# A change to a kernel

A Trainium2 kernel in raw Bass. Each change is traced through the code before it is run; then its result is given, and at the end why.

## The inputs

From the reference program:

~~~python
kernel_name = 'mk_cond_resid_d4_seqx_r8_958dd9'
~~~

The reference program's inputs, by name, type and shape:

~~~text
x: float32 [128, 32, 256]
itok_B_1_198: int32 [128]
itok_Bx257_0_4111: int32 [128, 257]
itok_B_37_3939: int32 [128]
itok_B_0_6: int32 [128]
itok_B_0_7: int32 [128]
fside_8xS_0: float32 [8, 32]
L0_cond_weights: float32 [200, 32, 32]
L1_cond_Wq: float32 [256, 256]
L1_cond_Wk: float32 [128, 256]
L1_cond_Wv: float32 [128, 256]
L1_cond_Wo: float32 [256, 256]
L1_cond_q_norm_scale: float32 [32]
L1_cond_k_norm_scale: float32 [32]
L1_cond_k_blocks: float32 [4112, 4, 16, 32]
L1_cond_v_blocks: float32 [4112, 4, 16, 32]
L2_cond_W: float32 [256, 256]
L2_cond_A: float32 [8, 16, 256]
L2_cond_Bm: float32 [8, 256, 16]
L2_cond_scalings: float32 [8]
L3_cond_weights: float32 [8, 32, 32]
~~~

## The kernel

This version passes the check below. Parts that the changes do not touch are left out, as marked.

~~~python
import numpy as np
import concourse.bass as bass
from concourse import mybir
from contextlib import ExitStack
F32 = mybir.dt.float32
I32 = mybir.dt.int32
ALU = mybir.AluOpType
ACT = mybir.ActivationFunctionType
AX = mybir.AxisListType
P = 128
B, T, D = 128, 32, 256
ROWS = B * T
BPT = P // T
TILES = ROWS // P
G, GSZ, HD = 4, 2, 32
# ... lines 16 to 18 left out
BLK = 16
# ... lines 20 to 27 left out
WS = 3
NW = B * WS
RS = 11
RSP = 12
KEYS = RS * BLK
KC = KEYS // 2
PH = 4
# ... lines 35 to 40 left out
RANK = 16
NAD = P // RANK
# ... lines 43 to 56 left out
def build(nc, a):
    ctx = ExitStack()
    with ctx:
        def sb(name, shape, dt=F32):
            return ctx.enter_context(nc.sbuf_tensor(name, shape, dt))
        def sem(name):
            return ctx.enter_context(nc.semaphore(name))
# ... lines 64 to 73 left out
        writer_keys = dram("writer_keys", [NW])
        block_rows = dram("block_rows", [NW * BLK, 2 * KV])
        block_rows_by_b = block_rows.rearrange("(b j o) e -> j b (o e)", j=WS, o=BLK)
# ... lines 77 to 81 left out
        k_slots = dram("k_slots", [2, B * RSP], I32)
        v_slots = dram("v_slots", [2, B * G * RSP], I32)
        ident = sb("ident", [P, P])
# ... lines 85 to 89 left out
        head_scale = sb("head_scale", [P, G])
# ... lines 91 to 103 left out
        slot_idx = sb("slot_idx", [P, PH, 2 * 3 + 2 * RSP], I32)
        slot_now = sb("slot_now", [P, 2 * 3 + 2 * RSP], I32)
# ... lines 106 to 108 left out
        w_idx = sb("w_idx", [P, WS], I32)
        idx_cols = sb("idx_cols", [P, 4], I32)
        arena = sb("arena", [P, 25600])
        rows_all = arena[:, 0:12288].rearrange("p (j e) -> p j e", j=WS)
        rows_kv = arena[:, 0:12288].rearrange("p (j o n e) -> p j n o e", j=WS, o=BLK, n=2)
        blk_k = arena[:, 12288:18432].rearrange("p (j e) -> p j e", j=WS)
        blk_v = arena[:, 18432:24576].rearrange("p (j e) -> p j e", j=WS)
        k_raw = arena[:, 0:6144].rearrange("p (u g o d) -> p u g o d", u=3, g=G, o=BLK)
        v_raw = arena[:, 6144:11776]
# ... lines 118 to 132 stand in the diff
        hot_w = small[:, 544:544 + NBLK]
        iota_row = small[:, 816:816 + NBLK]
        wkey_bc = small[:, 1088:1088 + NW]
        order_bc = small[:, 1472:1472 + NW]
        scrap = small[:, 1856:1856 + NW]
        m_bc = small[:, 2240:2240 + B]
        tmp_bc = small[:, 2368:2368 + B]
        read_blk = small[:, 2496:2496 + RSP]
        read_w = small[:, 2512:2512 + RSP]
        wblk = small[:, 2528:2528 + WS]
        wkey = small[:, 2532:2532 + WS]
        own_w = small[:, 2540:2540 + WS]
        limits = small[:, 2544:2553].rearrange("p (n j) -> p n j", j=WS)
# ... lines 146 to 157 left out
        same_key = small[:, 2880:2880 + NW]
        later_key = small[:, 544:544 + NW]
        table_i = sb("table_i", [P, NBLK], I32)
        kv_bc_i = sb("kv_bc_i", [P, 2, B], I32)
        r_int = sb("r_int", [P, 2 * RSP + 2 * G * RSP], I32)
# ... lines 163 to 166 left out
        PAIRS = TILES // 2
# ... lines 168 to 177 left out
        qt = [cut(at, 512).rearrange("p (h r) -> p h r", h=GSZ) for at in (6656, 7168, 1024, 4096)]
# ... lines 179 to 201 left out
        q_bd = [q_area[:, 1024 * s:1024 * s + 1024].rearrange("p (b g n) -> p b g n", b=BPT, g=G) for s in range(2)]
        oT_ph = small[:, 0:GSZ * PROWS].rearrange("p (h r) -> p h r", h=GSZ)
        low = small[:, GSZ * PROWS:GSZ * PROWS + 512]
        bank = [ctx.enter_context(nc.psum_tensor(f"bank{i}", [P, 512], F32)) for i in range(8)]
        names = """weights_in qkv_in const_in table_in kv_in idx_in w0_gath w3_gath w0_eye w3_eye w0_out w3_out w0_in w3_in b3_in
            w0_clear w3_clear row_const tab_const pool_const ident_ready pool_step held wtr_done wtr_moved w_eye dve_pre
            angles_ready act_pre dve_tab keys_out keys_back xt_in0 xt_in1 xt_in2 xt_in3 l0_done x1_ready x1_out0 x1_out1
# ... lines 209 to 215 stand in the diff
            o_moved y_done y_moved lo_done lo_moved x3_done x3_moved l3_done l3_moved out_done0 out_done1""".split()
        S = {n: sem(n) for n in names}
        block = ctx.enter_context(nc.Block())
        def rounds(do, last):
            for r in range(last):
                do(r, r % 4, lambda lo, hi=99: lo <= r < hi)
# ... lines 222 to 228 left out
        wtr = []
        for c in range(2):
            for oc in range(2):
                wtr.append((wq_n[:, oc, c * P:c * P + P],
                            wqkv[:, c, 0:D].rearrange("p (h g d) -> p g h d", h=GSZ, g=G)[:, 2 * oc:2 * oc + 2], True))
            wtr.append((wk_n[:, c * P:c * P + P], wqkv[:, c, D:D + KV], False))
            wtr.append((wv_n[:, c * P:c * P + P], wqkv[:, c, D + KV:D + 2 * KV], False))
        for oc in range(2):
            for h in range(GSZ):
                wtr.append((wo_p[:, oc, h, :],
                            woT[:, h, oc * P:oc * P + P], False))
            for c in range(2):
                wtr.append((w_n[:, oc, c * P:c * P + P], wT[:, c, oc * P:oc * P + P], False))
            wtr.append((a_n[:, oc * P:oc * P + P], aT[:, oc, :], False))
# ... lines 243 to 249 stand in the diff
                             (kv_col[:, 0:1], a["itok_B_37_3939"].rearrange("(b o) -> b o", o=1))):
                sp.dma_start(dst, src).then_inc(S["table_in"], 16)
            lens = a["itok_B_37_3939"].rearrange("(o b) -> o b", o=1)
            sp.dma_start(kv_bc_i[:, 0, :], lens.broadcast_to([P, B])).then_inc(S["kv_in"], 16)
# ... lines 254 to 259 stand in the diff
                        sp.wait_ge(S["l0_done"], r - 3)
                    sp.dma_start(xt[s4], x_rows[PAIR * r:PAIR * r + PAIR, :].rearrange("(i p) d -> p i d", p=P)
                                 ).then_inc(S[f"xt_in{s4}"], 16)
                if on(3, PAIRS + 3):
                    here = r - 3
# ... lines 265 to 271 stand in the diff
                                     (bm_n[:, 0], a["L2_cond_Bm"].rearrange("n (c p) r -> c p n r", p=P)[0]),
                                     (bm_n[:, 1], a["L2_cond_Bm"].rearrange("n (c p) r -> c p n r", p=P)[1])):
                        sp.dma_start(dst, src).then_inc(S["weights_in"], 16)
            rounds(a1, PAIRS + 3)
            for s in range(2):
                sp.wait_ge(S[f"x1_out{s}"], 16 * (PAIRS // 2))
            def a2(r, s4, on):
                if on(0, PAIRS):
                    if on(4):
                        sp.wait_ge(S["q_done"], r - 3)
                    elif on(2):
                        sp.wait_ge(S["kv_done"], PAIRS)
                    sp.dma_start(x1q[s4], x1_T.rearrange("c p r -> p c r")[:, :, PAIR * r:PAIR * r + PAIR]
                                 ).then_inc(S[f"x1_in{s4}"], 16)
# ... lines 286 to 297 stand in the diff
                for j in range(BPT):
                    sp.dma_start(w3_bd[T * j:T * j + T, :, T * j:T * j + T],
                                 w3_by_b.rearrange("(i j) (t d) -> j t i d", j=BPT, d=T)[j][:, bass.ds(ph * 8, 8), :]
                                 ).then_inc(S["w3_in"], 16)
            def store(ph, i):
                sp.wait_ge(S["l3_moved"], 8 * ph + i + 1)
                sp.dma_start(out_rows[bass.ds(ph * PROWS + i * P, P), :], o_t[i % 2]).then_inc(S[f"out_done{i % 2}"], 16)
            def load_q(ph, half):
                sp.dma_start(qT_ph[:, :, half * UROWS:(half + 1) * UROWS],
                             q_T.rearrange("h p r -> p h r")[:, :, bass.ds(ph * PROWS + half * UROWS, UROWS)]).then_inc(S[f"q_in{half}"], 16)
            def load_x1(ph, half):
                sp.dma_start(xT_ph[:, :, half * UROWS:(half + 1) * UROWS],
                             x1_T.rearrange("c p r -> p c r")[:, :, bass.ds(ph * PROWS + half * UROWS, UROWS)]
                             ).then_inc(S[f"x1_unit{half}"], 16)
            def phase(ph, later, more):
                if later:
                    sp.wait_ge(S["x3_done"], 8 * ph - 4)
                load_x1(ph, 0)
                if later:
                    for i in range(4, 8):
                        store(ph - 1, i)
                    sp.wait_ge(S["x3_done"], 8 * ph)
                load_x1(ph, 1)
                if later:
                    sp.wait_ge(S["l3_done"], 8 * ph)
                else:
                    sp.wait_ge(S["w3_clear"], 1)
                load_w3(ph)
                if more:
                    sp.wait_ge(S["qbd_ready"], 8 * ph + 4)
# ... lines 328 to 330 left out
                if more:
                    sp.wait_ge(S["qbd_ready"], 8 * ph + 8)
# ... lines 333 to 339 left out
            for s in range(2):
                sp.wait_ge(S[f"out_done{s}"], 16 * PH * 4)
        @block.gpsimd
        def _(pool):
# ... lines 344 to 362 left out
            link(g.memset(ident[:, :], 0.0))
            link(g.affine_select(out=ident[:, :], in_=ident[:, :], compare_op=ALU.not_equal, fill=1.0, base=0,
                                 pattern=[[-1, P]], channel_multiplier=1))
            g.engine_nop().then_inc(S["ident_ready"], 1)
            g.iota(order_bc, pattern=[[1, WS], [WS, B]], base=1, channel_multiplier=0,
                   allow_small_or_imprecise_dtypes=True).then_inc(S["row_const"], 1)
            g.iota(own_w, pattern=[[1, WS]], base=1, channel_multiplier=WS,
                   allow_small_or_imprecise_dtypes=True).then_inc(S["row_const"], 1)
# ... lines 371 to 377 stand in the diff
            g.indirect_dma_start(gathered[:, 1, :], None, a["L3_cond_weights"].rearrange("s c d -> s (c d)"),
                                 bass.IndirectOffsetOnAxis(ap=idx_cols[:, 1:2], axis=0),
                                 bounds_check=7, oob_is_err=False).then_inc(S["w3_gath"], 16)
# ... lines 381 to 392 stand in the diff
                g.tensor_tensor(w_n[:, oc, oc * P:oc * P + P], w_n[:, oc, oc * P:oc * P + P], ident[:, :], op=ALU.add
                                ).then_inc(S["w_eye"], 1)
                for h in range(GSZ):
                    g.tensor_copy(wo_p[:, oc, h, :].rearrange("p (g d) -> p g d", g=G),
                                  wo_n[:, oc, :].rearrange("p (g h d) -> p g h d", g=G, h=GSZ)[:, :, h, :]).then_inc(S["w_eye"], 1)
            pool.wait_ge(S["w3_gath"], 32)
            for j in range(BPT):
                m = mask_wide[T * j:T * j + T, :]
                link(g.memset(m, 0.0))
                link(g.affine_select(out=m, in_=m, compare_op=ALU.is_ge, fill=NEG, base=OFFS,
                                     pattern=[[-1, KEYS + OFFS]], channel_multiplier=1))
# ... lines 404 to 410 stand in the diff
                for i in range(2):
                    g.indirect_dma_start(block_rows, bass.IndirectOffsetOnAxis(ap=row_idx[:, 2 * r + i:2 * r + i + 1], axis=0),
                                         kv_o[r][:, i, :], None, bounds_check=NW * BLK - 1, oob_is_err=False
                                         ).then_inc(S["rows_out"], 16)
                if r == 0:
                    link(g.memset(head_scale[:, :], SCALE))
                    link(g.affine_select(out=head_scale[:, :], in_=head_scale[:, :], compare_op=ALU.is_ge, fill=0.0, base=0,
                                         pattern=[[-T, BPT]], channel_multiplier=1))
                    link(g.affine_select(out=head_scale[:, :], in_=head_scale[:, :], compare_op=ALU.is_ge, fill=0.0, base=T - 1,
# ... lines 420 to 428 stand in the diff
                              rows_kv[:, j, 1, :, :].rearrange("p o (g d) -> p g o d", g=G)).then_inc(S["v_spread"], 1)
                pool.wait_ge(S["v_spread"], j + 1)
                pool.dma_start(merged_v.rearrange("(b j) e -> j b e", j=WS)[j], blk_v[:, j, :]).then_inc(S["merged_v_out"], 16)
            pool.wait_ge(S["slots_back"], 64)
            pool.wait_ge(S["k_spread"], WS)
            def gather(n, i):
                done = ("orig_in", "merged_in")[n]
                if i < 3:
                    g.indirect_dma_start(k_raw[:, i].rearrange("p g o d -> p (g o d)"), None, (k_by_block, merged_k)[n],
                                         bass.IndirectOffsetOnAxis(ap=slot_now[:, 3 * n + i:3 * n + i + 1], axis=0),
                                         bounds_check=(CACHE, NW)[n] - 1, oob_is_err=False).then_inc(S[done], 16)
                else:
                    r = i - 3
                    c = 6 + RSP * n + r
                    g.indirect_dma_start(v_raw[:, ROW_G * r:ROW_G * (r + 1)], None, (v_by_head, merged_v_by_head)[n],
                                         bass.IndirectOffsetOnAxis(ap=slot_now[:, c:c + 1], axis=0),
                                         bounds_check=(CACHE, NW)[n] * G - 1, oob_is_err=False).then_inc(S[done], 16)
            NG = 3 + RS
            g.tensor_copy(slot_now[:, :], slot_idx[:, 0, :]).then_inc(S["slots_now"], 1)
# ... lines 448 to 451 left out
            pool.wait_ge(S["merged_k_out"], 16 * WS)
            pool.wait_ge(S["merged_v_out"], 16 * WS)
            for i in range(NG):
                gather(1, i)
            pool.wait_ge(S["qtr_done"], PAIRS)
            def phase(ph, later, more):
                for b in range(PB + 1):
                    if b < PB:
# ... lines 460 to 464 left out
                        g.tensor_tensor(masks[b % 8], mask_wide[:, bass.ds(at, KEYS)],
                                        cols[:, 15:16].broadcast_to([P, KEYS]), op=ALU.add).then_inc(S["mask_ready"], 1)
# ... lines 467 to 487 left out
        def _(pe):
# ... lines 489 to 491 left out
            for n in range(NQKV):
                if n >= 4:
                    pe.wait_ge(S["wtr_moved"], n - 3)
                nc.tensor.transpose(bank[n % 4][:, 0:P], wtr[n][0], ident[:, :]).then_inc(S["wtr_done"], 1)
            pe.wait_ge(S["wtr_moved"], NQKV)
            pe.wait_ge(S["w0_in"], 16 * 2 * BPT)
            def a1(r, s4, on):
                s = s4 % 2
                if on(0, PAIRS):
                    if on(2):
                        pe.wait_ge(S["x1_ready"], r - 1)
                    pe.wait_ge(S[f"xt_in{s4}"], 16 + 4 * (r - s4))
                    for i in range(2):
                        for c in range(2):
                            last = mm(bank[s][:, c * PAIR + i * P:c * PAIR + i * P + P], xt[s4][:, i, c * P:c * P + P],
                                      w0_bd[r // 8][:, (2 * r + i) % 16, :], start=True, stop=True)
                    last.then_inc(S["l0_done"], 1)
                if on(1, PAIRS + 1):
                    pe.wait_ge(S["x1_ready"], r)
# ... lines 511 to 513 left out
                    for i in range(2):
                        for c in range(2):
                            last = mm(bank[2 + (r - 1) % 4][:, i * 256:i * 256 + 256], x1t[1 - s][:, c, i * P:i * P + P],
                                      wqkv[:, c, D:2 * D], start=c == 0, stop=c == 1)
                    last.then_inc(S["kv_done"], 1)
# ... lines 519 to 532 stand in the diff
                    pe.wait_ge(S[f"x1_in{s4}"], 16 + 4 * (r - s4))
                    if on(4):
                        pe.wait_ge(S["dve_q"], 5 * (r - 4) + 2)
                    else:
                        pe.wait_ge(S["dve_a"], 5 * (PAIRS - 4 + r) + 2)
                        pe.wait_ge(S["v_copied"], PAIRS - 3 + r)
                    for i in range(2):
                        for c in range(2):
                            last = mm(bank[2 + s4][:, i * 256:i * 256 + 256], x1q[s4][:, c, i * P:i * P + P],
                                      wqkv[:, c, 0:D], start=c == 0, stop=c == 1)
                    last.then_inc(S["q_done"], 1)
                if on(2, PAIRS + 2):
                    pe.wait_ge(S["q_ready"], r - 1)
# ... lines 546 to 551 stand in the diff
                            last = nc.tensor.transpose(bank[6 + s][:, h * PAIR + i * P:h * PAIR + i * P + P],
                                                       q_o[s][:, i, h * P:h * P + P], ident[:, :])
                    last.then_inc(S["qtr_done"], 1)
            rounds(a2, PAIRS + 2)
            def finish(w, piece, first):
# ... lines 557 to 559 left out
                if what == "y":
# ... lines 561 to 565 left out
                    for h in range(GSZ):
                        last = mm(bank[5 + q][:, :], woT[:, h, q * P:q * P + P], oT_ph[:, h, r0:r0 + UROWS],
                                  start=h == 0, stop=h == GSZ - 1)
                    last.then_inc(S["y_done"], 1)
                elif what == "lo":
                    pe.wait_ge(S["y_moved"], 2 * unit + 2)
                    for c in range(2):
                        last = mm(bank[5][:, :], aT[:, c, :], xT_ph[:, c, r0:r0 + UROWS], start=c == 0, stop=c == 1)
                    last.then_inc(S["lo_done"], 1)
                elif what == "x3":
# ... lines 576 to 581 left out
                    mm(bank[6][:, 0:D], low[:, q * P:q * P + P], bT[:, :], start=False, stop=True).then_inc(S["x3_done"], 1)
                else:
                    pe.wait_ge(S["x3_moved"], 4 * unit + q + 1)
                    pe.wait_ge(S["w3_in"], 16 * BPT * turn)
                    if q or not first:
                        pe.wait_ge(S["l3_moved"], 4 * unit + q)
                    mm(bank[7][:, 0:D], w3_bd[:, 4 * half + q, :], x3[q % 2], start=True, stop=True).then_inc(S["l3_done"], 1)
# ... lines 589 to 599 left out
            def phase(ph, later, more):
# ... lines 601 to 603 left out
                for step in range(STEPS):
                    b = step
                    if b < PB:
                        if b % BPT == 0:
                            pe.wait_ge(S["qbd_ready"], 8 * ph + b // BPT + 1)
# ... lines 609 to 666 left out
        def _(dve):
# ... lines 668 to 693 left out
            v.tensor_scalar(wkey[:, 2:3], wkey[:, 2:3], -1.0, None, ALU.add).then_inc(S["dve_tab"], 1)
# ... lines 695 to 720 left out
            dve.wait_ge(S["keys_back"], 16)
# ... lines 722 to 740 left out
            dve.wait_ge(S["key_step"], 4 * WS + 1)
# ... lines 742 to 773 left out
            def rotate_heads(heads, table, at, chain):
                v.tensor_tensor(by_head(rot_c, heads), by_head(nrm, heads),
                                table[:, 0, at, :][:, :, None, :].broadcast_to([P, 2, heads, HD]), op=ALU.mult).then_inc(S[chain], 1)
# ... lines 777 to 781 left out
            def a1(r, s4, on):
                s = s4 % 2
                if on(1, PAIRS + 1):
                    dve.wait_ge(S["sq_done"], r)
                    v.reduce_sum(ssum[1 - s][:, 0:2 * G], sq[1 - s][:, 0:2 * KV].rearrange("p (h d) -> p h d", d=HD), axis=AX.X
                                 ).then_inc(S["ms_done"], 1)
                if on(2, PAIRS + 2):
# ... lines 789 to 792 left out
                    v.reciprocal(rstd[s][:, 0:2 * G], rtmp[s][:, 0:2 * G]).then_inc(S["dve_a"], 1)
                if r == 2:
                    dve.wait_ge(S["idx_turned"], 1)
                    for j in range(BPT):
                        v.tensor_copy(row_idx[T * j:T * j + T, :], bank[7][0:T, j:B:BPT]).then_inc(S["idx_ready"], 1)
# ... lines 798 to 800 left out
                if on(2, PAIRS + 2):
                    dve.wait_ge(S["dve_a"], base + 1)
                    ps = bank[2 + (s4 - 2) % 4][:, :].rearrange("p (i h d) -> p i h d", i=2, d=HD)
                    scale_heads(ps[:, :, 0:G, :], G, rstd[s][:, 0:2 * G], "dve_a")
                    dve.wait_ge(S["dve_a"], base + 2)
                    rotate_heads(G, tables, slice(2 * r - 4, 2 * r - 2), "dve_a")
                if on(6):
                    match_step(r - 6)
# ... lines 809 to 815 stand in the diff
            link(v.tensor_scalar(idx_cols[:, 3:4], kv_col[:, 1:2], 4, None, ALU.logical_shift_right))
            link(v.tensor_copy(cols[:, 2:3], idx_cols[:, 3:4]))
            link(v.tensor_scalar(adapt[:, :], n_idx_bc[:, :], cols[:, 2:3], cols[:, 0:1], ALU.is_equal, ALU.mult))
# ... lines 819 to 822 left out
            for n, t in enumerate((r_a, r_b)):
                link(v.tensor_copy(r_int[:, RSP * n:RSP * n + RSP].rearrange("p (q u) -> p q u", u=3),
                                   t.rearrange("p (u q) -> p q u", u=3)))
                for g in range(G):
                    link(v.tensor_scalar(r_int[:, 24 + 48 * n + RSP * g:24 + 48 * n + RSP * g + RSP], t, float(G), float(g),
                                         ALU.mult, ALU.add))
            v.engine_nop().then_inc(S["dve_tab"], 1)
            def a2(r, s4, on):
                s = s4 % 2
                if on(1, PAIRS + 1):
                    dve.wait_ge(S["qsq_done"], r)
                    v.reduce_sum(ssum[1 - s][:, 0:2 * H], sq[1 - s].rearrange("p (h d) -> p h d", d=HD), axis=AX.X
                                 ).then_inc(S["qms_done"], 1)
                if on(2, PAIRS + 2):
                    base = 5 * (r - 2)
                    dve.wait_ge(S["qsqrt_done"], r - 1)
                    if on(3):
                        dve.wait_ge(S["q_ready"], r - 2)
                    else:
                        dve.wait_ge(S["rows_ready"], PAIRS)
                    v.reciprocal(rstd[s], rtmp[s]).then_inc(S["dve_q"], 1)
                    dve.wait_ge(S["dve_q"], base + 1)
                    ps = bank[2 + (s4 - 2) % 4][:, :].rearrange("p (i h d) -> p i h d", i=2, d=HD)
                    scale_heads(ps, H, rstd[s], "dve_q")
                    dve.wait_ge(S["dve_q"], base + 2)
                    rotate_heads(H, q_tables, slice(2 * r - 4, 2 * r - 2), "dve_q")
                    dve.wait_ge(S["dve_q"], base + 5)
                    if on(4):
                        dve.wait_ge(S["qtr_done"], r - 3)
                    v.tensor_tensor(q_o[s].rearrange("p i n -> p (i n)"), rot_c, rot_s, op=ALU.add).then_inc(S["q_ready"], 1)
# ... lines 853 to 879 left out
            def move_keys(ph, u, later):
# ... lines 881 to 883 left out
                for o4 in (1, 3):
                    n = 4 * u + o4
                    dve.wait_ge(S["ktr_done"], 12 * ph + n + 1)
                    v.tensor_copy(
                        kT[:, :, u * 64:u * 64 + 16 * q].rearrange("p b (r o) -> p b r o", o=BLK)[:, :, :, 4 * o4:4 * o4 + 4],
                        bank[n % 2][:, :].rearrange("p (o b r) -> p b r o", o=4, r=4)[:, :, 0:q, :]).then_inc(S["ktr_moved1"], 1)
            def expand(ph, q4):
                if q4 % 4 == 0:
                    dve.wait_ge(S[f"q_in{q4 // 4}"], 16 * (ph + 1))
                if q4 >= 2:
                    dve.wait_ge(S["s_done"], ph * PB + BPT * (q4 - 1))
# ... lines 895 to 900 left out
            def phase(ph, later, more):
                for step in range(STEPS + 1):
# ... lines 903 to 939 left out
                    if b >= 0 and b % 8 == 7:
# ... lines 941 to 944 left out
                        v.tensor_copy(oT_ph[:, :, 256 * i8:256 * i8 + 256].rearrange("p h (b t) -> p b h t", b=8),
                                      bank[4][:, :].rearrange("p (b h t) -> p b h t", b=8, h=GSZ)).then_inc(S["o_moved"], 1)
# ... lines 947 to 967 left out
        def _(act):
            s_ = nc.scalar
            for n, name in enumerate(("itok_B_1_198", "itok_B_0_7")):
                act.dma_start(idx_cols[:, n:n + 1], a[name].rearrange("(b o) -> b o", o=1)).then_inc(S["idx_in"], 16)
            ones = lambda n: a[n].rearrange("(o d) -> o d", o=1)
            act.dma_start(gain[:, 0, :], ones("L1_cond_q_norm_scale").broadcast_to([P, HD])).then_inc(S["const_in"], 16)
            act.dma_start(gain[:, 1, :], ones("L1_cond_k_norm_scale").broadcast_to([P, HD])).then_inc(S["const_in"], 16)
            act.dma_start(n_idx_bc[:, :], ones("itok_B_0_6").broadcast_to([P, B])).then_inc(S["const_in"], 16)
            act.dma_start(cols[:, 0:1], a["L2_cond_scalings"].rearrange("(n o) -> n o", o=1)[:, None, :].broadcast_to([NAD, RANK, 1])
                          ).then_inc(S["const_in"], 16)
            act.wait_ge(S["w0_gath"], 16)
# ... lines 979 to 994 stand in the diff
            for half in range(2):
                s_.activation(tables[:, 0, :, 16 * half:16 * half + 16], turn_c, ACT.Sin).then_inc(S["act_pre"], 1)
# ... lines 997 to 1003 stand in the diff
                    s_.activation(dst, src, ACT.Copy).then_inc(S["wtr_moved"], 1)
            for n in range(NQKV):
                move_weight(n)
            act.wait_ge(S["w3_gath"], 32)
            s_.activation(gathered[:, 1, 0::T + 1], gathered[:, 1, 0::T + 1], ACT.Identity, bias=1.0).then_inc(S["w3_eye"], 1)
            act.wait_ge(S["w3_eye"], 1)
            act.dma_start(w3_by_b, gathered[:, 1, :]).then_inc(S["w3_out"], 16)
            act.dma_start(b3_by_b, gathered_b).then_inc(S["w3_out"], 16)
            def a1(r, s4, on):
                s = s4 % 2
# ... lines 1014 to 1020 stand in the diff
                        act.wait_ge(S["dve_a"], 5 * (r - 4) + 1)
                    s_.activation(rtmp[s][:, 0:2 * G], ssum[s][:, 0:2 * G], ACT.Sqrt, scale=1.0 / HD, bias=eps_t[:, 0:1]
                                  ).then_inc(S["sqrt_done"], 1)
                if on(0, PAIRS):
# ... lines 1025 to 1028 left out
                    elif on(0, 1):
                        act.wait_ge(S["w3_out"], 32)
                    s_.activation(x1t[s].rearrange("p c r -> p (c r)"), bank[s][:, :], ACT.Copy).then_inc(S["x1_ready"], 1)
                if on(1, PAIRS + 1):
                    act.wait_ge(S["kv_done"], r)
                    if on(3):
                        act.wait_ge(S["ms_done"], r - 2)
# ... lines 1036 to 1057 stand in the diff
                              rows_kv[:, j, 0, :, :].rearrange("p o (g d) -> p g o d", g=G), ACT.Copy).then_inc(S["k_spread"], 1)
                act.wait_ge(S["k_spread"], j + 1)
# ... lines 1060 to 1069 stand in the diff
                    act.wait_ge(S["qms_done"], r - 1)
                    if on(4):
                        act.wait_ge(S["dve_q"], 5 * (r - 4) + 1)
                    else:
                        act.wait_ge(S["dve_a"], 5 * PAIRS)
                    s_.activation(rtmp[s], ssum[s], ACT.Sqrt, scale=1.0 / HD, bias=eps_t[:, 0:1]).then_inc(S["qsqrt_done"], 1)
                if on(0, PAIRS):
                    act.wait_ge(S["q_done"], r + 1)
                    if on(2):
                        act.wait_ge(S["qms_done"], r - 1)
# ... lines 1080 to 1092 stand in the diff
                what, q = piece
                if what == "x3":
                    act.wait_ge(S["x3_done"], 4 * unit + q + 1)
                    if q > 1 or not first:
                        act.wait_ge(S["l3_done"], 4 * unit + q - 1)
                    s_.activation(x3[q % 2], bank[6][:, 0:D], ACT.Copy).then_inc(S["x3_moved"], 1)
                elif what == "l3":
# ... lines 1100 to 1102 left out
                    s_.activation(o_t[q % 2], bank[7][:, 0:D], ACT.Identity, bias=b3_all[:, bass.ds(q0 + q, 1)]
                                  ).then_inc(S["l3_moved"], 1)
            def sort_keys(ph, u, later):
# ... lines 1106 to 1111 left out
                s_.activation(k_perm[u % 2][1].rearrange("p o (g d) -> p o g d", g=G),
                     k_raw[:, u, :, 8:16, :].rearrange("p g o d -> p o g d"), ACT.Copy).then_inc(S["k_sorted0"], 1)
            def move_keys(ph, u, later):
# ... lines 1115 to 1117 left out
                for o4 in (0, 2):
                    n = 4 * u + o4
                    act.wait_ge(S["ktr_done"], 12 * ph + n + 1)
                    s_.activation(
                        kT[:, :, u * 64:u * 64 + 16 * q].rearrange("p b (r o) -> p b r o", o=BLK)[:, :, :, 4 * o4:4 * o4 + 4],
                        bank[n % 2][:, :].rearrange("p (o b r) -> p b r o", o=4, r=4)[:, :, 0:q, :], ACT.Copy).then_inc(S["ktr_moved0"], 1)
            def phase(ph, later, more):
                for step in range(STEPS + 1):
# ... lines 1126 to 1129 left out
                    if step < len(VTR):
                        for n in range(sum(VTR[:step]), sum(VTR[:step + 1])):
                            if n % 2 == 0:
# ... lines 1133 to 1136 left out
                                s_.activation(vK[0:KC, c, 4 * d4:4 * d4 + 4, :].rearrange("p d n -> p (d n)"), bank[2 + n % 3][0:KC, :],
                                              ACT.Copy).then_inc(S["vtr_moved0"], 1)
# ... lines 1139 to 1148 left out
                    if 0 <= b < PB:
# ... lines 1150 to 1154 left out
                        s_.activation(pT[b % 2][0:KC, :], bank[2 + b % 2][0:KC, :], ACT.Copy).then_inc(S["pt_moved"], 1)
# ... lines 1156 to 1187 left out
~~~

## The check

Each version is built for the chip and then run in the instruction-level simulator with its race detector on. The run must end, and the outputs must be finite and agree with the reference within bounds. A version can fail by a data race, a semaphore race, a deadlock, NaN or inf, wrong values, a read of memory that it has not written, or a refusal by the build. The simulator fills memory that was never written with NaN and refuses most reads of bytes that still belong to an earlier tile.

## Change 1, to the kernel above

~~~diff
--- before.py
+++ after.py
@@ -118,15 +118,16 @@
         kT = arena[:, 11776:17408].rearrange("p (b k) -> p b k", b=PB)
         vK = arena[:, 17408:25600].rearrange("p (c d n) -> p c d n", c=2, d=HD)
         ring = sb("ring", [P, 8032])
-        stage = ring[:, 4608:7680]
+        stage = ring[:, 4608:5632]
         wq_n = stage[:, 0:512].rearrange("p (c n) -> p c n", c=2)
         wk_n = stage[:, 512:768]
         wv_n = stage[:, 768:1024]
-        wo_n = stage[:, 1024:1536].rearrange("p (c n) -> p c n", c=2)
-        w_n = stage[:, 1536:2048].rearrange("p (c n) -> p c n", c=2)
-        a_n = stage[:, 2048:2304]
-        wo_p = stage[:, 2560:3072].rearrange("p (c h n) -> p c h n", c=2, h=GSZ)
-        bm_n = stage[:, 2304:2560].rearrange("p (c n r) -> p c n r", c=2, n=NAD)
+        late = arena[:, 20480:22528]
+        wo_n = late[:, 0:512].rearrange("p (c n) -> p c n", c=2)
+        w_n = late[:, 512:1024].rearrange("p (c n) -> p c n", c=2)
+        a_n = late[:, 1024:1280]
+        wo_p = late[:, 1536:2048].rearrange("p (c h n) -> p c h n", c=2, h=GSZ)
+        bm_n = late[:, 1280:1536].rearrange("p (c n r) -> p c n r", c=2, n=NAD)
         small = sb("small", [P, 3264])
         table = small[:, 0:TP]
         hot_r = small[:, 272:272 + NBLK]
@@ -209,7 +210,7 @@
             kv_done sq_done ms_done sqrt_done v_copied dve_a rows_ready reader_step rows_out
             key_step idx_sent idx_turned idx_ready base_sorted base_out rows_in0 rows_in1 rows_in2 k_spread v_spread
             x1_in0 x1_in1 x1_in2 x1_in3 q_done qsq_done
-            qms_done qsqrt_done dve_q q_ready qtr_done qt_ready qt_out0 qt_out1 qt_out2 qt_out3 blk_in0 blk_in1 blk_in2
+            qms_done qsqrt_done dve_q q_ready qtr_done qt_ready qt_out0 qt_out1 qt_out2 qt_out3 blk_in0 blk_in2
             merged_k_out merged_v_out slots_out slots_back q_in0 q_in1 x1_unit0 x1_unit1
             orig_in merged_in slots_now k_sorted0 k_sorted1 ktr_done ktr_moved0 ktr_moved1 vtr_done vtr_moved0
             vtr_moved1 qbd_ready mask_ready s_done shifted_done exp_done inv_done norm_done pt_done pt_moved av_done
@@ -243,7 +244,9 @@
             wtr.append((bm_n[:, oc].rearrange("p n r -> p (n r)"), bT[:, oc * P:oc * P + P], False))
         NWT = len(wtr)
         NQKV = 8
-        SPREAD_AT = 7
+        BASE = (0, 2)
+        SPREAD_AT = 5
+        WTR_AT = 4
         @block.sync
         def _(sp):
             for dst, src in ((table_i[:, :], a["itok_Bx257_0_4111"]),
@@ -254,6 +257,10 @@
             for dst, src in ((wq_n, a["L1_cond_Wq"].rearrange("(c p) d -> p c d", p=P)),
                              (wk_n, a["L1_cond_Wk"]), (wv_n, a["L1_cond_Wv"])):
                 sp.dma_start(dst, src).then_inc(S["qkv_in"], 16)
+            sp.wait_ge(S["dve_tab"], 1)
+            sp.dma_start(writer_keys.rearrange("(j b) -> b j", j=WS), wkey, allow_slow_non_contiguous=True).then_inc(S["keys_out"], 16)
+            sp.wait_ge(S["keys_out"], 16)
+            sp.dma_start(wkey_bc, writer_keys.rearrange("(o w) -> o w", o=1).broadcast_to([P, NW])).then_inc(S["keys_back"], 16)
             def a1(r, s4, on):
                 if on(0, PAIRS):
                     if on(4):
@@ -265,7 +272,7 @@
                     sp.wait_ge(S["x1_ready"], r - 2)
                     sp.dma_start(x1_T.rearrange("c p r -> p c r")[:, :, PAIR * here:PAIR * here + PAIR], x1t[here % 2]
                                  ).then_inc(S[f"x1_out{here % 2}"], 16)
-                if r == 3:
+                if r == 2:
                     for dst, src in ((wo_n, a["L1_cond_Wo"].rearrange("(c p) d -> p c d", p=P)),
                                      (w_n, a["L2_cond_W"].rearrange("(c p) d -> p c d", p=P)),
                                      (a_n, a["L2_cond_A"].rearrange("n r d -> (n r) d")),
@@ -286,12 +293,12 @@
                 if r == 3:
                     sp.wait_ge(S["w3_out"], 32)
                     sp.dma_start(b3_all[:, :], b3_by_b.rearrange("(i j) d -> (j d) i", j=BPT), allow_slow_non_contiguous=True).then_inc(S["b3_in"], 16)
-                if on(5, PAIRS + 5):
-                    here = r - 5
-                    sp.wait_ge(S["qt_ready"], r - 4)
+                if on(6, PAIRS + 6):
+                    here = r - 6
+                    sp.wait_ge(S["qt_ready"], r - 5)
                     sp.dma_start(q_T.rearrange("h p r -> p h r")[:, :, PAIR * here:PAIR * here + PAIR], qt[here % 4]
                                  ).then_inc(S[f"qt_out{here % 4}"], 16)
-            rounds(a2, PAIRS + 5)
+            rounds(a2, PAIRS + 6)
             for s in range(4):
                 sp.wait_ge(S[f"qt_out{s}"], 16 * (PAIRS // 4))
             def load_w3(ph):
@@ -371,7 +378,8 @@
             g.iota(t_io, pattern=[[1, T]], base=0, channel_multiplier=0,
                    allow_small_or_imprecise_dtypes=True).then_inc(S["row_const"], 1)
             pool.wait_ge(S["dve_tab"], 1)
-            for j in range(WS):
+            pool.wait_ge(S["w0_in"], 16 * 2 * BPT)
+            for j in BASE:
                 for dst, src in ((blk_k, k_by_block), (blk_v, v_by_block)):
                     g.indirect_dma_start(dst[:, j, :], None, src, bass.IndirectOffsetOnAxis(ap=w_idx[:, j:j + 1], axis=0),
                                          bounds_check=CACHE - 1, oob_is_err=False).then_inc(S[f"blk_in{j}"], 16)
@@ -381,12 +389,12 @@
             g.indirect_dma_start(gathered_b, None, a["fside_8xS_0"],
                                  bass.IndirectOffsetOnAxis(ap=idx_cols[:, 1:2], axis=0),
                                  bounds_check=7, oob_is_err=False).then_inc(S["w3_gath"], 16)
-            for j in range(WS):
+            for i, j in enumerate(BASE):
                 pool.wait_ge(S[f"blk_in{j}"], 32)
                 for n, blk in enumerate((blk_k, blk_v)):
                     g.tensor_copy(rows_kv[:, j, n, :, :].rearrange("p o (g d) -> p o g d", g=G),
                                   blk[:, j, :].rearrange("p (g o d) -> p o g d", g=G, o=BLK)).then_inc(S["base_sorted"], 1)
-                pool.wait_ge(S["base_sorted"], 2 * j + 2)
+                pool.wait_ge(S["base_sorted"], 2 * i + 2)
                 pool.dma_start(block_rows_by_b[j], rows_all[:, j, :]).then_inc(S["base_out"], 16)
             pool.wait_ge(S["weights_in"], 16 * 5)
             for oc in range(2):
@@ -404,7 +412,7 @@
                 link(g.affine_select(out=m, in_=m, compare_op=ALU.is_ge, fill=NEG, base=WINDOW - 1 - OFFS,
                                      pattern=[[1, KEYS + OFFS]], channel_multiplier=-1))
             pool.wait_ge(S["idx_ready"], BPT)
-            pool.wait_ge(S["base_out"], 16 * WS)
+            pool.wait_ge(S["base_out"], 16 * len(BASE))
             for r in range(PAIRS):
                 pool.wait_ge(S["rows_ready"], r + 1)
                 pool.wait_ge(S["v_copied"], r + 1)
@@ -420,9 +428,21 @@
                                          pattern=[[T, BPT]], channel_multiplier=-1))
                     g.memset(cols[:, 15:16], 0.0).then_inc(S["pool_const"], 1)
                     g.memset(w3_bd[:, :, :], 0.0).then_inc(S["w3_clear"], 1)
+            pool.wait_ge(S["dve_tab"], 2)
+            for n in range(2):
+                pool.dma_start(k_slots[n].rearrange("(b e) -> b e", e=RSP), r_int[:, RSP * n:RSP * n + RSP]).then_inc(S["slots_out"], 16)
+                pool.dma_start(v_slots[n].rearrange("(b e) -> b e", e=G * RSP),
+                               r_int[:, 24 + 48 * n:24 + 48 * n + 48]).then_inc(S["slots_out"], 16)
             pool.wait_ge(S["rows_out"], 16 * TILES)
             for j in range(WS):
                 pool.dma_start(rows_all[:, j, :], block_rows_by_b[j]).then_inc(S[f"rows_in{j}"], 16)
+            pool.wait_ge(S["slots_out"], 64)
+            for n in range(2):
+                pool.dma_start(slot_idx[:, :, 3 * n:3 * n + 3],
+                               k_slots[n].rearrange("(h p u) -> p h u", p=P, u=3)).then_inc(S["slots_back"], 16)
+                pool.dma_start(slot_idx[:, :, 6 + RSP * n:6 + RSP * n + RSP],
+                               v_slots[n].rearrange("(h p r) -> p h r", p=P, r=RSP)).then_inc(S["slots_back"], 16)
+            pool.wait_ge(S["wtr_done"], NWT)
             for j in range(WS):
                 pool.wait_ge(S[f"rows_in{j}"], 16)
                 g.tensor_copy(blk_v[:, j, :].rearrange("p (g o d) -> p g o d", g=G, o=BLK),
@@ -519,14 +539,15 @@
                 if r == 1:
                     pe.wait_ge(S["idx_sent"], 1)
                     nc.tensor.transpose(bank[7][0:T, 0:B], row_to, ident[:, :]).then_inc(S["idx_turned"], 1)
+                n = NQKV + r - WTR_AT
+                if NQKV <= n < NWT:
+                    if n == NQKV:
+                        pe.wait_ge(S["weights_in"], 16 * 5)
+                        pe.wait_ge(S["w_eye"], 6)
+                    elif n >= NQKV + 2:
+                        pe.wait_ge(S["wtr_moved"], n - 1)
+                    nc.tensor.transpose(bank[6][:, P * (n % 2):P * (n % 2) + P], wtr[n][0], ident[:, :]).then_inc(S["wtr_done"], 1)
             rounds(a1, PAIRS + 1)
-            pe.wait_ge(S["weights_in"], 16 * 5)
-            pe.wait_ge(S["w_eye"], 6)
-            pe.wait_ge(S["x1_ready"], PAIRS)
-            for n in range(NQKV, NWT):
-                if n >= NQKV + 2:
-                    pe.wait_ge(S["wtr_moved"], n - 1)
-                nc.tensor.transpose(bank[n % 2][:, 0:P], wtr[n][0], ident[:, :]).then_inc(S["wtr_done"], 1)
             def a2(r, s4, on):
                 s = s4 % 2
                 if on(0, PAIRS):
@@ -546,6 +567,7 @@
                     if on(4):
                         pe.wait_ge(S["qt_ready"], r - 3)
                     elif on(2, 3):
+                        pe.wait_ge(S["wtr_moved"], NWT)
                         pe.wait_ge(S["idx_ready"], BPT)
                     for h in range(GSZ):
                         for i in range(2):
@@ -809,7 +831,7 @@
                 if on(2, PAIRS + 2):
                     dve.wait_ge(S["dve_a"], base + 5)
                     if r == 2:
-                        dve.wait_ge(S["base_sorted"], 2 * WS)
+                        dve.wait_ge(S["base_sorted"], 2 * len(BASE))
                     v.tensor_tensor(kv_o[r - 2][:, :, 0:KV], rot_c[:, 0:2 * KV].rearrange("p (i n) -> p i n", i=2),
                                     rot_s[:, 0:2 * KV].rearrange("p (i n) -> p i n", i=2), op=ALU.add).then_inc(S["rows_ready"], 1)
             rounds(a1, PAIRS + 2)
@@ -979,16 +1001,12 @@
             s_.activation(gathered[:, 0, 0::T + 1], gathered[:, 0, 0::T + 1], ACT.Identity, bias=1.0).then_inc(S["w0_eye"], 1)
             act.wait_ge(S["w0_eye"], 1)
             act.dma_start(w0_by_b, gathered[:, 0, :]).then_inc(S["w0_out"], 16)
-            act.wait_ge(S["dve_tab"], 1)
-            act.dma_start(writer_keys.rearrange("(j b) -> b j", j=WS), wkey, allow_slow_non_contiguous=True).then_inc(S["keys_out"], 16)
             act.wait_ge(S["w0_out"], 16)
             act.wait_ge(S["w0_clear"], 2)
             for j in range(BPT):
                 for h in range(2):
                     act.dma_start(w0_bd[h][T * j:T * j + T, :, T * j:T * j + T],
                                   w0_by_b.rearrange("(h i j) (t d) -> h j t i d", j=BPT, h=2, d=T)[h, j]).then_inc(S["w0_in"], 16)
-            act.wait_ge(S["keys_out"], 16)
-            act.dma_start(wkey_bc, writer_keys.rearrange("(o w) -> o w", o=1).broadcast_to([P, NW])).then_inc(S["keys_back"], 16)
             act.wait_ge(S["angles_ready"], 2)
             s_.activation(tables[:, 1, :, 0:16], turn_b, ACT.Sin, scale=-1.0).then_inc(S["act_pre"], 1)
             s_.activation(tables[:, 1, :, 16:32], turn_b, ACT.Sin).then_inc(S["act_pre"], 1)
@@ -997,7 +1015,7 @@
             def move_weight(n):
                 _, dst, by_head = wtr[n]
                 act.wait_ge(S["wtr_done"], n + 1)
-                src = bank[n % (4 if n < NQKV else 2)][:, 0:P]
+                src = bank[n % 4][:, 0:P] if n < NQKV else bank[6][:, P * (n % 2):P * (n % 2) + P]
                 if by_head:
                     s_.activation(dst, src.rearrange("p (g h d) -> p g h d", g=2, h=2), ACT.Copy).then_inc(S["wtr_moved"], 1)
                 else:
@@ -1014,7 +1032,7 @@
                 if on(2, PAIRS + 2):
                     ps = bank[2 + (s4 - 2) % 4][:, :].rearrange("p (i n) -> p i n", i=2)
                     if r == 2:
-                        act.wait_ge(S["base_sorted"], 2 * WS)
+                        act.wait_ge(S["base_sorted"], 2 * len(BASE))
                     s_.activation(kv_o[r - 2][:, :, KV:2 * KV], ps[:, :, KV:2 * KV], ACT.Copy).then_inc(S["v_copied"], 1)
                     act.wait_ge(S["ms_done"], r - 1)
                     if on(4):
@@ -1036,22 +1054,9 @@
                     ps = bank[2 + (s4 - 1) % 4][:, :].rearrange("p (i n) -> p i n", i=2)
                     s_.activation(sq[1 - s][:, 0:2 * KV].rearrange("p (i n) -> p i n", i=2), ps[:, :, 0:KV], ACT.Square
                                   ).then_inc(S["sq_done"], 1)
+                if NQKV <= NQKV + r - WTR_AT - 1 < NWT:
+                    move_weight(NQKV + r - WTR_AT - 1)
             rounds(a1, PAIRS + 2)
-            for n in range(NQKV, NWT):
-                move_weight(n)
-            def slots_out():
-                act.wait_ge(S["dve_tab"], 2)
-                for n in range(2):
-                    act.dma_start(k_slots[n].rearrange("(b e) -> b e", e=RSP), r_int[:, RSP * n:RSP * n + RSP]).then_inc(S["slots_out"], 16)
-                    act.dma_start(v_slots[n].rearrange("(b e) -> b e", e=G * RSP),
-                                 r_int[:, 24 + 48 * n:24 + 48 * n + 48]).then_inc(S["slots_out"], 16)
-            def slots_back():
-                act.wait_ge(S["slots_out"], 64)
-                for n in range(2):
-                    act.dma_start(slot_idx[:, :, 3 * n:3 * n + 3],
-                                 k_slots[n].rearrange("(h p u) -> p h u", p=P, u=3)).then_inc(S["slots_back"], 16)
-                    act.dma_start(slot_idx[:, :, 6 + RSP * n:6 + RSP * n + RSP],
-                                 v_slots[n].rearrange("(h p r) -> p h r", p=P, r=RSP)).then_inc(S["slots_back"], 16)
             def spread_keys(j):
                 act.wait_ge(S[f"rows_in{j}"], 16)
                 s_.activation(blk_k[:, j, :].rearrange("p (g o d) -> p g o d", g=G, o=BLK),
@@ -1060,10 +1065,6 @@
                 act.dma_start(merged_k.rearrange("(b j) e -> j b e", j=WS)[j], blk_k[:, j, :]).then_inc(S["merged_k_out"], 16)
             def a2(r, s4, on):
                 s = s4 % 2
-                if r == 1:
-                    slots_out()
-                if r == 2:
-                    slots_back()
                 if SPREAD_AT <= r < SPREAD_AT + WS:
                     spread_keys(r - SPREAD_AT)
                 if on(2, PAIRS + 2):
@@ -1080,13 +1081,13 @@
                     else:
                         act.wait_ge(S["ms_done"], PAIRS)
                     s_.activation(sq[s], bank[2 + s4][:, :], ACT.Square).then_inc(S["qsq_done"], 1)
-                if on(2, PAIRS + 2):
-                    act.wait_ge(S["qtr_done"], r - 1)
-                    here = (s4 - 2) % 4
-                    if on(6):
-                        act.wait_ge(S[f"qt_out{here}"], 4 * (r - 2 - here))
-                    s_.activation(qt[here].rearrange("p h r -> p (h r)"), bank[6 + s][:, :], ACT.Copy).then_inc(S["qt_ready"], 1)
-            rounds(a2, PAIRS + 2)
+                if on(3, PAIRS + 3):
+                    act.wait_ge(S["qtr_done"], r - 2)
+                    here = (s4 - 3) % 4
+                    if on(7):
+                        act.wait_ge(S[f"qt_out{here}"], 4 * (r - 3 - here))
+                    s_.activation(qt[here].rearrange("p h r -> p (h r)"), bank[7 - s][:, :], ACT.Copy).then_inc(S["qt_ready"], 1)
+            rounds(a2, PAIRS + 3)
             act.wait_ge(S["b3_in"], 16)
             def finish(w, piece, first):
                 unit, q0 = w
~~~

### Trace

1. Hunks in order.
 - `stage` shrinks. `wo_n`, `w_n`, `a_n`, `wo_p`, `bm_n` move to `late`, arena columns 20480:22528.
 - Semaphore `blk_in1` goes away.
 - `BASE = (0, 2)`, `SPREAD_AT = 5`, `WTR_AT = 4` are set.
 - The `keys_out` and `keys_back` DMAs move from act to sp.
 - Late weight loads go from sp round 3 to round 2.
 - q_T stores lag 6 rounds instead of 5.
 - Pool gathers and sorts bases for j = 0 and 2 only, after `w0_in`. The waits on `base_sorted` and `base_out` shrink to match.
 - The slot DMAs move from act to pool, and a `wtr_done` wait precedes the `blk_v` spread.
 - Weight transposes 8 and up move into PE's `a1`, in two 128-column slots of bank 6 (called halves below). Act moves them inside its own `a1`.
 - `qtr` gains a `wtr_moved` wait, and act's qt copy lags one more round and reads `bank[7 - s]`.

2. `late` against the arena. `blk_v` starts at 18432 with 2048 columns per j, so j=0 is 18432:20480, j=1 is 20480:22528 and j=2 is 22528:24576. `late` is exactly `blk_v[:, 1, :]`. Within it, `wo_n` 0:512, `w_n` 512:1024, `a_n` 1024:1280, `bm_n` 1280:1536 and `wo_p` 1536:2048 are disjoint. Does a base gather write there? `for j in BASE` skips j=1. The next write is pool's spread copy, behind `pool.wait_ge(S["wtr_done"], NWT)`, after every transpose has read its source. The pool edits finish before PE reads, by `w_eye` 6. Closed for the printed users. Lines 168 to 201, which might place other views in the arena, are left out.

3. Skipping j=1. T=32 and BLK=16: 32 rows starting at offset 0..15 always cover rows 16..31 of the span, so the middle block is written in full by its own batch if its rows go to its own slot. Do they? `row_idx` comes from the key exchange, and its scatter is bounded with `oob_is_err=False`. If two writers share a key and one is the target of both, the other's j=1 rows in `block_rows` now have no writer, yet `pool.dma_start(rows_all[:, j, :], block_rows_by_b[j])` still reads all of j=1. Before the change the base rows filled them. Whether this occurs rests on lines 695 to 740, which are left out. It stays a possible fault of unwritten memory, later in the run.

4. Keys on sp. `sp.wait_ge(S["dve_tab"], 1)` follows sp's own table, kv and qkv loads. `wkey[:, 2:3]` is the printed op that increments `dve_tab`, and act used the same threshold. `keys_out` is waited at 16 before the read-back, so the DRAM round trip is ordered, as the Trainium skill (DMA: Bandwidth & Descriptors) requires. The x loads only start later. Closed.

5. Counts of the late transposes. Each oc adds 2 (`wo_p`), 2 (`w_n`), 1 (`a_n`) and 1 (`bm_n`), so 6, and NWT = 8 + 12 = 20. TILES = 4096/128 = 32 and PAIRS = 16. PE's `n = 8 + r - 4` gives n=8 at r=4, n=9 at r=5, n=19 at r=15; `rounds(a1, 17)` covers it. Act moves n=8 at r=5 and n=19 at r=16; `rounds(a1, 18)` covers it. `weights_in` at sp round 2 depends only on early rounds, and pool reaches `w_eye` without a PE round above 3. No cycle shows.

6. Bank 6, first trips. PE writes `bank[6][:, P * (n % 2):...]`, and act reads `bank[6][:, P * (n % 2):...]`.
 - n=8, PE r=4: half 0, `wtr_done` becomes 9.
 - n=9, PE r=5: half 1. The branches are `n == NQKV` and `n >= NQKV + 2`, so n=9 has no wait on `wtr_moved`.
 - Act r=5: after `kv_done` 5 comes Square, then `move_weight(8)`, which waits `wtr_done >= 9` and reads half 0.
 Is PE's write of n=9 ordered with act's read of n=8? PE issues n=9 straight after the kv matmul that gives `kv_done` 5, and act's read needs only `wtr_done` 9, already there. PE has no wait on that move and act has no wait on n=9. They are unordered.

7. Middle and last trips. n=10 at PE r=6 waits `wtr_moved >= 9`, which says n=8 was moved. It then writes half 0 while act's `move_weight(9)`, admitted by `wtr_done >= 10`, may be reading half 1. n=19 waits `wtr_moved >= 18`, so n=17 is out, but n=18 may still be under way. The distance of two is right for bytes: no half is overwritten before it is read. The open question is the bank.

8. The bank rule. The Trainium skill (PSUM) says two engines on one bank × quadrant at once raise a collision even at disjoint columns, a TensorE write against a ScalarE read included, and that guarding must be by bank and quadrant, not by address. Both accesses span all 128 partitions, so all quadrants match. The removed code used `bank[n % 2]`, two banks, for which the wait of two was enough; the first eight use `bank[n % 4]`. Here both slots sit in one bank and the wait was not tightened to n.

9. Could another wait in the round close it? PE at r=6 waits `x1_ready >= 5`, `xt_in`, then `x1_ready >= 6`. Act raises `x1_ready` to 6 in its r=5 before it reaches the end of that round, where n=8 is moved, and to 7 in r=6 before moving n=9. So at r=6 PE's waits do not cover the move of n=9. The kv bank waits, partly hidden in lines 511 to 513, would have to cover act's own later step: act's move 9 sits after `kv_done` 6, which PE raises just before transpose n=10. No wait placed ahead of that kv matmul can cover a move that itself follows `kv_done` 6. The pair is unordered whatever the hidden lines hold.

10. Bank 6 into `a2`. At r=2 PE waits `wtr_moved >= NWT` before writing bank 6; bank 7 was freed by `idx_ready`. Act's qt copy at r=3 has s=1, so `bank[6]`, after `qtr_done >= 1`. PE at r=4 waits `qt_ready >= 1`, filled by act r=3. Act at r=7 waits `qt_out0 >= 16`, given by sp at r=6. At r=18 act copies pair 15, and sp stores it at r=21 of 22 rounds. Closed.

11. Slots on pool. `dve_tab` 2 is raised by DVE after its `a1`, which needs nothing later from pool. `slots_out` 64 is four DMAs and `slots_back` 64 is four more. Act's `spread_keys` at r=5 waits `rows_in{j}`, issued by pool before its `slots_out` wait. Closed.

12. Ranking. The unordered PE write and act read in bank 6 recurs for n=9 to 19 and is fixed by the printed waits. It comes well before the possible read of unwritten `block_rows`, which depends on hidden code. Timing might keep the accesses apart, since act does a Square first, but nothing enforces that. The forecast is a race report on PSUM bank 6.

Verdict before the run: it fails with a data race (chance of passing: 26 in 100).

### Result

The version failed with a data race.

~~~text
PsumBankConflict: PSUM bank conflict (core 0): Activation READ(bank6) and the earlier PE WRITE(bank6) both use PSUM bank 6, partitions 0-31, and nothing orders them: the earlier instruction is PE instruction #55 and engine Activation is only synchronized with PE instructions through #54.
Prior Instruction I-2743 :  PE Matmult out=[dt.float32@bank6_set+128:[[512, 128], [1, 128]]] in=[dt.float32@ident_set:[[128, 128], [1, 128]], dt.float32@arena_set+22144:[[25600, 128], [1, 128]]] start_tensor_calc=True stop_tensor_calc=True is_transpose=True tile_size=(128, 128) tile_position=(0, 0)  update:S[wtr_done]++1
Current Instruction I-8303 : ACT Activation wait:S[wtr_done]>=9 out=[dt.float32@woT_set:[[512, 128], [1, 128]]] in=[dt.float32@bank6_set:[[512, 128], [1, 128]], 0, 1, 0] func=ActivationFunctionType.Copy  update:S[wtr_moved]++1
~~~

## Why change 1 failed

Another version passed the same check. Against the failing version (the hunks that bear on the fault; 2 others are left out):

~~~diff
--- before.py
+++ after.py
@@ -544,9 +545,11 @@
                     if n == NQKV:
                         pe.wait_ge(S["weights_in"], 16 * 5)
                         pe.wait_ge(S["w_eye"], 6)
-                    elif n >= NQKV + 2:
+                    elif n == NQKV + 1:
+                        pe.wait_ge(S["idx_ready"], BPT)
+                    else:
                         pe.wait_ge(S["wtr_moved"], n - 1)
-                    nc.tensor.transpose(bank[6][:, P * (n % 2):P * (n % 2) + P], wtr[n][0], ident[:, :]).then_inc(S["wtr_done"], 1)
+                    nc.tensor.transpose(bank[6 + n % 2][:, 0:P], wtr[n][0], ident[:, :]).then_inc(S["wtr_done"], 1)
             rounds(a1, PAIRS + 1)
             def a2(r, s4, on):
                 s = s4 % 2
@@ -568,7 +571,6 @@
                         pe.wait_ge(S["qt_ready"], r - 3)
                     elif on(2, 3):
                         pe.wait_ge(S["wtr_moved"], NWT)
-                        pe.wait_ge(S["idx_ready"], BPT)
                     for h in range(GSZ):
                         for i in range(2):
                             last = nc.tensor.transpose(bank[6 + s][:, h * PAIR + i * P:h * PAIR + i * P + P],
@@ -1015,7 +1017,7 @@
             def move_weight(n):
                 _, dst, by_head = wtr[n]
                 act.wait_ge(S["wtr_done"], n + 1)
-                src = bank[n % 4][:, 0:P] if n < NQKV else bank[6][:, P * (n % 2):P * (n % 2) + P]
+                src = bank[n % 4][:, 0:P] if n < NQKV else bank[6 + n % 2][:, 0:P]
                 if by_head:
                     s_.activation(dst, src.rearrange("p (g h d) -> p g h d", g=2, h=2), ACT.Copy).then_inc(S["wtr_moved"], 1)
                 else:
~~~

The Act read waits only for `wtr_done` at 9, the increment of transpose n=8 into `bank[6][:, 0:P]`. The next transpose, n=9, writes `bank[6]` at +128. Its source at 22144 is 20480 + 1536 + 128, the h=1 part of `wo_p` for oc=0. The branches `n == NQKV` and `n >= NQKV + 2` give n=9 no wait on `wtr_moved`. PE issues it right after the matmul that raises `kv_done` to 5, and Act's move of n=8 also follows that count. So Act is ordered only through PE #54, and n=9 is #55. From n=10 on, `pe.wait_ge(S["wtr_moved"], n - 1)` leaves the move of n-1 open in the same way.

The rule comes from the message and the PSUM page: one bank and quadrant collides even at disjoint columns. The removed loop had the same distance of two, but `bank[n % 2]` put neighbours in different banks.

`bank[6 + n % 2]` in both the PE write and `src` cures it: the `n - 1` wait now covers the previous user of the same bank. `idx_ready` before n=9 protects DVE's read of bank 7. A chip would be exposed too: by that page an overlap raises `PSUM_COLLISION` and can corrupt the read. Whether the two overlap in time there is not run.

The trace in hindsight. Steps 6 to 9 decided it: step 6 names the exact pair, the n=9 write against the n=8 read, and step 8 the bank rule. The recount holds: NWT is 20, n=9 falls at PE round 5, and `wtr_done` 9 admits the move of n=8. Step 3 rested on left-out lines for `row_idx` and the key match; the failing run settles nothing there. Two hunks of the passing version are not printed, so the lines shown do not tell whether it still has the suspected unwritten read. Whether the failing version would have met that read is not run.

To carry over. When transposes that alternated between two PSUM banks are packed into column slots of one bank, check the wait distance against the bank and quadrant: a wait that frees only the same slot leaves the next TensorE write unordered with the ScalarE read of the other slot.
